# A change to a kernel

A Trainium2 kernel in Tile for eight cores. Each change is traced through the code before it is run; then its result is given, and at the end why.

## The inputs

From the reference program:

~~~python
kernel_name = 'mk_recurrent_d2_jaxref_r8_aeaab0'
~~~

The reference program's inputs, by name, type and shape, before any split over the cores:

~~~text
L0_attn_hidden_states: bfloat16 [2, 512, 256]
L0_attn_Wq: bfloat16 [256, 256]
L0_attn_Wk: bfloat16 [256, 64]
L0_attn_Wv: bfloat16 [256, 64]
L0_attn_Wo: bfloat16 [256, 256]
L0_ffn_w_gate_up: bfloat16 [2048, 256]
L0_ffn_w_down: bfloat16 [256, 1024]
L1_attn_W_in: bfloat16 [768, 256]
L1_attn_b_in: bfloat16 [768]
L1_attn_W_out: bfloat16 [256, 256]
L1_attn_b_out: bfloat16 [256]
L1_ffn_router_w: bfloat16 [256, 8]
L1_ffn_gate_w: bfloat16 [8, 256, 512]
L1_ffn_up_w: bfloat16 [8, 256, 512]
L1_ffn_down_w: bfloat16 [8, 512, 256]
~~~

## The kernel

This version passes the check below. Lines that stand in the diff are not repeated here, as marked.

~~~python
import numpy as np
import ml_dtypes
from concourse import mybir
import concourse.bass as bass
BF = mybir.dt.bfloat16
F32 = mybir.dt.float32
F16 = mybir.dt.float16
U32 = mybir.dt.uint32
# ... lines 9 to 14 stand in the diff
def _tables():
    f0 = 1.0 / THETA ** (np.arange(0, 8, 2, dtype=np.float32) / 8.0)
# ... lines 17 to 23 stand in the diff
    own = np.zeros((8, 128, 4 * 128 + 8), np.float32)
    for r in range(8):
        t = slice((r % 4) * 128, (r % 4) * 128 + 128)
        own[r, :, 0:128] = c1[t].T
        own[r, :, 128:256] = s1[t].T
        own[r, :, 256:384] = c1[t]
        own[r, :, 384:512] = s1[t]
        own[r, :, 512 + (r // 4) * 4: 516 + (r // 4) * 4] = 1.0
    cst = np.zeros((128, 128 + 8), np.float32)
    cst[:, 0:128] = np.eye(128)
    cst[:, 128:136] = np.arange(8)[None, :]
    bf = ml_dtypes.bfloat16
    return cs0, own.reshape(8 * 128, 520).astype(bf), cst.astype(bf)
def kernel(tc, ins, outs):
    nc = tc.nc
    V, A, G, T, S = nc.vector, nc.scalar, nc.gpsimd, nc.tensor, nc.sync
    cs0_np, own_np, cst_np = _tables()
    cs0_d = nc.inline_tensor(cs0_np, name="cs0_tab")
    own_d = nc.inline_tensor(own_np, name="own_tab")
    cst_d = nc.inline_tensor(cst_np, name="cst_tab")
# ... lines 44 to 75 stand in the diff
        for c in range(2):
            for g in (0, 1024):
# ... lines 78 to 95 stand in the diff
        for e in range(8):
# ... lines 97 to 351 stand in the diff
        qr = cp.tile([128, 2, 128], BF, name="qr")
# ... lines 353 to 399 stand in the diff
        V.tensor_tensor(out=fin[:], in0=yp[:], in1=g1[:], op=ALU.mult)
        res = cp.tile([128, 256], BF, name="res")
        V.tensor_tensor(out=res[:], in0=fin[:], in1=x1[:], op=ALU.add)
        every = cp.tile([128, 8, 256], BF, name="every")
        with tc.collective(replica_groups=[list(range(8))], shared_outs=[every[:]], sems=1) as cc:
            (recv,) = cc.sems
            inc = cc.remote_dma_broadcast_einops(every[:], res[:], remote_sem=recv, repeat="R p f -> S p R f")
            cc.wait_inc(recv, inc, acquire=[every[:]])
        S.dma_start(out=out.rearrange("b s d -> (b s) d").rearrange("(r p) f -> p r f", p=128), in_=every[:])
~~~

## The check

Each version is built for the chip and then run in the instruction-level simulator with its race detector on. The run must end, and the outputs must be finite and agree with the reference within bounds. A version can fail by a data race, a semaphore race, a deadlock, NaN or inf, wrong values, a read of memory that it has not written, or a refusal by the build. The simulator fills memory that was never written with NaN and refuses most reads of bytes that still belong to an earlier tile. Tile gives a tile its slot at its first write; tiles of one tag take their slots in the order in which the code first writes them, while other ready work may be reordered; a deadlock over slots is found when the kernel is built. The race detector takes semaphore waits and drains, with what follows from them, as order. Queue order serves between TensorE's matmuls and transposes, except in the row-tile case below; on another engine it does not order a compute instruction's write after an earlier compute instruction's read, whatever the distance. It also counts as data races, when nothing orders them, two engines on one PSUM bank and 32-partition quadrant, reads included; two matmuls from different row tiles of one tiling mode into one bank and quadrant; and two Pool instructions in which different Q7 cores both read or both write the same 16 partitions, the cores being counted from each operand's start partition. A wait on an engine's compute instruction covers its earlier compute instructions. Most reads of SBUF or PSUM bytes last written under another tensor's name are refused, padding included.

## Change 1, to the kernel above

~~~diff
--- before.py
+++ after.py
@@ -9,6 +9,7 @@
 ALU = mybir.AluOpType
 AX = mybir.AxisListType
 ACTF = mybir.ActivationFunctionType
+ENG = mybir.EngineType
 THETA = 10000.0
 def input_shard_spec():
     return {"L0_attn_hidden_states": ("core_a", None, None)}
@@ -17,7 +18,7 @@
     pos = np.arange(512, dtype=np.float32)
     ang = pos[:, None] * np.repeat(f0, 2)[None, :]
     sg8 = np.where(np.arange(8) % 2 == 0, -1.0, 1.0)[None, :]
-    cs0 = np.concatenate([np.cos(ang), np.sin(ang) * sg8], axis=1).astype(np.float32)
+    cs0 = np.concatenate([np.cos(ang), np.ones((512, 8)), np.sin(ang) * sg8], axis=1).astype(np.float32)
     f1 = 1.0 / THETA ** (np.arange(0, 128, 2, dtype=np.float32) / 128.0)
     a1 = pos[:, None] * np.repeat(f1, 2)[None, :]
     c1, s1 = np.cos(a1), np.sin(a1) * np.where(np.arange(128) % 2 == 0, -1.0, 1.0)[None, :]
@@ -44,32 +45,22 @@
     x = ins["L0_attn_hidden_states"][:, :, :].rearrange("b s d -> (b s) d")
     out = outs[0]
     with tc.sbuf_pool(name="c", bufs=1) as cp, tc.sbuf_pool(name="w", bufs=2) as wp, \
-            tc.psum_pool(name="ps", bufs=1) as pp:
-        def psS(shape, dt=F32, name="S"):
-            return pp.tile(shape, dt, name=name, tag="S", bufs=3)
-        def psT(shape, dt=F32, name="T"):
-            return pp.tile(shape, dt, name=name, tag="T", bufs=2)
-        def psM(shape, dt=F32, name="M"):
-            return pp.tile(shape, dt, name=name, tag="M", bufs=3)
-        pid = A.partition_id()
+            tc.psum_pool(name="ps", bufs=1) as pp, \
+            tc.manual_schedule(engines={ENG.PE, ENG.Activation, ENG.DVE, ENG.Pool, ENG.SP}):
+        bank = {"S": 3, "T": 2, "mp": 1, "gu": 1, "ops": 1}
+        def ps(tag, shape, dt=F32):
+            return pp.tile(shape, dt, name=tag, tag=tag, bufs=bank[tag])
         xb = cp.tile([128, 4, 256], BF, name="xb")
-        S.dma_start(out=xb[:], in_=x.rearrange("(a p) d -> p a d", p=128))
-        xo = cp.tile([128, 256], BF, name="xo")
-        A.dma_start(out=xo[:], in_=x[bass.ds((pid % 4) * 128, 128), :])
-        rpq = cp.tile([128, 16], F32, name="rpq")
-        A.dma_start(out=rpq[:], in_=cs0_d[bass.ds((pid % 4) * 128, 128), :])
-        own = cp.tile([128, 520], BF, name="own")
-        A.dma_start(out=own[:], in_=own_d[bass.ds(pid * 128, 128), :])
+        A.dma_start(out=xb[:], in_=x.rearrange("(a p) d -> p a d", p=128))
         xT = cp.tile([128, 2, 512], BF, name="xT")
         S.dma_start_transpose(out=xT[:], in_=x)
+        wx = cp.tile([128, 2, 544], BF, name="wx")
+        A.dma_start(out=wx[:, :, 0:64], in_=ins["L0_attn_Wk"].rearrange("(k p) c -> p k c", p=128))
+        A.dma_start(out=wx[:, :, 64:128], in_=ins["L0_attn_Wv"].rearrange("(k p) c -> p k c", p=128))
+        A.dma_start(out=wx[:, :, 160:416], in_=ins["L0_attn_Wq"].rearrange("(k p) c -> p k c", p=128))
         cst = cp.tile([128, 136], BF, name="cst")
         S.dma_start(out=cst[:], in_=cst_d[:, :])
-        wkv = cp.tile([128, 2, 128], BF, name="wkv")
-        S.dma_start(out=wkv[:, :, 0:64], in_=ins["L0_attn_Wk"].rearrange("(k p) c -> p k c", p=128))
-        S.dma_start(out=wkv[:, :, 64:128], in_=ins["L0_attn_Wv"].rearrange("(k p) c -> p k c", p=128))
-        wq = cp.tile([128, 2, 256], BF, name="wq")
-        S.dma_start(out=wq[:], in_=ins["L0_attn_Wq"].rearrange("(k p) c -> p k c", p=128))
-        rpk = cp.tile([128, 4, 16], F32, name="rpk")
+        rpk = cp.tile([128, 4, 24], F32, name="rpk")
         S.dma_start(out=rpk[:], in_=cs0_d[:, :].rearrange("(a p) c -> p a c", p=128))
         wguT = cp.tile([128, 2, 2048], BF, name="wguT")
         wgu = ins["L0_ffn_w_gate_up"]
@@ -78,18 +69,20 @@
                 S.dma_start_transpose(out=wguT[:, :, g + c * 512:g + c * 512 + 512], in_=wgu[g + c * 512:g + c * 512 + 512, :])
         wdT = cp.tile([128, 8, 256], BF, name="wdT")
         S.dma_start_transpose(out=wdT[:], in_=ins["L0_ffn_w_down"][:, :])
-        wo = cp.tile([128, 2, 256], BF, name="wo")
-        S.dma_start(out=wo[:], in_=ins["L0_attn_Wo"].rearrange("(k p) c -> p k c", p=128))
         winT = cp.tile([128, 2, 768], BF, name="winT")
         S.dma_start_transpose(out=winT[:], in_=ins["L1_attn_W_in"][:, :])
         woT = cp.tile([128, 2, 256], BF, name="woT")
         S.dma_start_transpose(out=woT[:], in_=ins["L1_attn_W_out"][:, :])
-        bpad = cp.tile([128, 1024 + 128], BF, name="bpad")
-        G.memset(bpad[:], 0.0)
+        wo = cp.tile([128, 2, 256], BF, name="wo")
+        S.dma_start(out=wo[:], in_=ins["L0_attn_Wo"].rearrange("(k p) c -> p k c", p=128))
+        bpad = cp.tile([1, 1024 + 128], BF, name="bpad")
         S.dma_start(out=bpad[0:1, 0:768], in_=ins["L1_attn_b_in"].rearrange("(o n) -> o n", o=1))
         S.dma_start(out=bpad[0:1, 768:1024], in_=ins["L1_attn_b_out"].rearrange("(o n) -> o n", o=1))
         rw = cp.tile([128, 2, 8], BF, name="rw")
         S.dma_start(out=rw[:], in_=ins["L1_ffn_router_w"].rearrange("(k p) e -> p k e", p=128))
+        pids = S.partition_id()
+        own = cp.tile([128, 520], BF, name="own")
+        S.dma_start(out=own[:], in_=own_d[bass.ds(pids * 128, 128), :])
         gw = [cp.tile([128, 2, 512], BF, name=f"gw{e}") for e in range(8)]
         uw = [cp.tile([128, 2, 512], BF, name=f"uw{e}") for e in range(8)]
         dw = [cp.tile([128, 4, 256], BF, name=f"dw{e}") for e in range(8)]
@@ -97,255 +90,374 @@
             S.dma_start(out=gw[e][:], in_=ins["L1_ffn_gate_w"][e].rearrange("(k p) i -> p k i", p=128))
             S.dma_start(out=uw[e][:], in_=ins["L1_ffn_up_w"][e].rearrange("(k p) i -> p k i", p=128))
             S.dma_start(out=dw[e][:], in_=ins["L1_ffn_down_w"][e].rearrange("(k p) i -> p k i", p=128))
+        pidp = T.partition_id()
+        pidv = V.partition_id()
         idb = cst[:, 0:128]
-        mhalf = cp.tile([128, 8], F32, name="mhalf")
-        G.memset(mhalf[:], -0.5)
-        onesb = cp.tile([128, 128], BF, name="onesb")
-        G.memset(onesb[:], 1.0)
-        kx = cp.tile([128, 4, 4, 64], BF, name="kx")
-        G.memset(kx[:], 0.0)
-        G.memset(kx[:, :, :, 48:49], 1.0)
+        meanw = cp.tile([128, 128], BF, name="meanw")
+        V.memset(meanw[:], 1.0 / 256)
+        onesb = cp.tile([1, 128], BF, name="onesb")
+        V.memset(onesb[:], 1.0)
+        mhalf = cp.tile([128, 4], F32, name="mhalf")
+        V.memset(mhalf[:], -0.5)
+        kx = cp.tile([128, 16, 64], BF, name="kx")
+        V.memset(kx[:], 0.0)
+        V.memset(kx[:, :, 48:49], 1.0)
         qx = cp.tile([128, 2, 4, 2, 64], BF, name="qx")
-        G.memset(qx[:], 0.0)
+        V.memset(qx[:], 0.0)
         negm = cp.tile([128, 8, 128], BF, name="negm")
-        G.memset(negm[:], 0.0)
+        V.memset(negm[:], 0.0)
         ve = cp.tile([128, 4, 4, 33], BF, name="ve")
-        G.memset(ve[:], 1.0)
-        def ln_stats(xt, n, name):
-            mv = wp.tile([128, n, 2], F32, name=name + "mv")
-            for i in range(n):
-                st = wp.tile([128, 6], F32, name=name + "st")
-                V.bn_stats(out=st[:], in_=xt(i))
-                V.bn_aggr(out=mv[:, i, :], in_=st[:])
-            rs = wp.tile([128, n], F32, name=name + "rs")
-            G.tensor_scalar(out=rs[:], in0=mv[:, :, 1], scalar1=1e-5, scalar2=None, op0=ALU.add)
-            G.tensor_tensor(out=rs[:], in0=rs[:], in1=mhalf[:, 0:n], op=ALU.pow)
-            return mv, rs
-        mvb, rsb = ln_stats(lambda i: xb[:, i, :], 4, "b")
-        mvo, rso = ln_stats(lambda i: xo[:], 1, "o")
-        nmr = cp.tile([128, 5], F32, name="nmr")
-        V.scalar_tensor_tensor(out=nmr[:, 0:4], in0=mvb[:, :, 0], scalar=-1.0, in1=rsb[:], op0=ALU.mult, op1=ALU.mult)
-        rsq = cp.tile([128, 1], F32, name="rsq")
-        V.tensor_scalar(out=rsq[:], in0=rso[:], scalar1=0.25, scalar2=None, op0=ALU.mult)
-        V.scalar_tensor_tensor(out=nmr[:, 4:5], in0=mvo[:, :, 0], scalar=-1.0, in1=rsq[:], op0=ALU.mult, op1=ALU.mult)
-        csp = psT([128, 384])
-        for k in range(2):
-            T.matmul(csp[:, 0:128], lhsT=onesb[:], rhs=wkv[:, k, :], start=k == 0, stop=k == 1)
-        for k in range(2):
-            T.matmul(csp[:, 128:384], lhsT=onesb[:], rhs=wq[:, k, :], start=k == 0, stop=k == 1)
-        tk = cp.tile([128, 4, 128], F32, name="tk")
+        V.memset(ve[:], 1.0)
+        dum = cp.tile([128, 8], F32, name="dum")
+        V.memset(dum[:], 0.0)
+        A.activation(dum[:, 0:4], dum[:, 4:8], ACTF.Exp)
+        for lo, n, b in ((128, 4, 0), (416, 16, 160)):
+            src = wx[:, :, b:b + n * 16].rearrange("p k (h d) -> p k h d", d=16)
+            dst = wx[:, :, lo:lo + n * 8].rearrange("p k (h d) -> p k h d", d=8)
+            for o in range(2):
+                for k in range(2):
+                    G.tensor_copy(dst[:, k, :, o:8:2], src[:, k, :, 1 - o:8:2])
+        ssq = cp.tile([128, 4], F32, name="ssq")
         for i in range(4):
-            A.activation(tk[:, i, :], csp[:, 0:128], ACTF.Copy, scale=nmr[:, i:i + 1])
-        tq = cp.tile([128, 256], F32, name="tq")
-        A.activation(tq[:], csp[:, 128:384], ACTF.Copy, scale=nmr[:, 4:5])
-        xop = psM([128, 2, 128], BF)
-        for k in range(2):
-            T.transpose(xop[:, k, :], xo[:, k * 128:(k + 1) * 128], idb)
-        xoT = cp.tile([128, 2, 128], BF, name="xoT")
-        A.copy(xoT[:], xop[:])
-        kvp = psS([128, 4, 128])
+            sqd = wp.tile([128, 256], BF, name="sqd")
+            A.activation(sqd[:], xb[:, i, :], ACTF.Square, scale=1.0 / 16, accum_out=ssq[:, i:i + 1])
+        mps = ps("gu", [128, 4])
         for i in range(4):
             for k in range(2):
-                T.matmul(kvp[:, i, :], lhsT=xT[:, k, i * 128:(i + 1) * 128], rhs=wkv[:, k, :], start=k == 0, stop=k == 1)
-        kvn = cp.tile([128, 4, 128], F32, name="kvn")
+                T.matmul(mps[:, i:i + 1], lhsT=xT[:, k, i * 128:(i + 1) * 128], rhs=meanw[:, 0:1], start=k == 0, stop=k == 1)
+        csk = ps("S", [128, 160])
+        csq = ps("S", [128, 384])
+        for k in range(2):
+            T.matmul(csk[:], lhsT=meanw[:], rhs=wx[:, k, 0:160], start=k == 0, stop=k == 1)
+        kvp = [ps("T", [128, 2, 160]) for _ in range(2)]
         for i in range(4):
-            V.scalar_tensor_tensor(out=kvn[:, i, :], in0=kvp[:, i, :], scalar=rsb[:, i:i + 1], in1=tk[:, i, :], op0=ALU.mult, op1=ALU.add)
-        qps = psS([128, 256])
-        for k in range(2):
-            T.matmul(qps[:], lhsT=xoT[:, k, :], rhs=wq[:, k, :], start=k == 0, stop=k == 1)
+            for k in range(2):
+                T.matmul(kvp[i // 2][:, i % 2, :], lhsT=xT[:, k, i * 128:(i + 1) * 128], rhs=wx[:, k, 0:160], start=k == 0, stop=k == 1)
+        for k in range(2):
+            T.matmul(csq[:], lhsT=meanw[:], rhs=wx[:, k, 160:544], start=k == 0, stop=k == 1)
+        qps = ps("S", [128, 384])
+        for k in range(2):
+            T.matmul(qps[:], lhsT=xT[:, k, bass.ds((pidp % 4) * 128, 128)], rhs=wx[:, k, 160:544], start=k == 0, stop=k == 1)
+        cs = cp.tile([128, 544], F32, name="cs")
+        A.activation(cs[:, 0:160], csk[:], ACTF.Copy, scale=256.0)
+        A.activation(cs[:, 160:544], csq[:], ACTF.Copy, scale=256.0)
+        sc = cp.tile([128, 4, 2], F32, name="sc")
+        V.tensor_scalar(out=sc[:, :, 1], in0=mps[:], scalar1=-1.0, scalar2=None, op0=ALU.mult)
+        m2 = cp.tile([128, 4], F32, name="m2")
+        V.scalar_tensor_tensor(out=m2[:], in0=sc[:, :, 1], scalar=-1.0, in1=sc[:, :, 1], op0=ALU.mult, op1=ALU.mult)
+        var = cp.tile([128, 4], F32, name="var")
+        V.scalar_tensor_tensor(out=var[:], in0=ssq[:], scalar=1e-5, in1=m2[:], op0=ALU.add, op1=ALU.add)
+        G.tensor_tensor(out=sc[:, :, 0], in0=var[:], in1=mhalf[:], op=ALU.pow)
+        kvu = cp.tile([128, 4, 160], F32, name="kvu")
+        for i in range(4):
+            V.scalar_tensor_tensor(out=kvu[:, i, :], in0=cs[:, 0:160], scalar=sc[:, i, 1:2], in1=kvp[i // 2][:, i % 2, :], op0=ALU.mult, op1=ALU.add)
+        so = cp.tile([128, 2], F32, name="so")
+        own_v = pidv % 4
+        V.tensor_copy(so[:].unsqueeze(1), sc[:, bass.ds(own_v, 1), :])
+        qu = cp.tile([128, 384], F32, name="qu")
+        V.scalar_tensor_tensor(out=qu[:], in0=cs[:, 160:544], scalar=so[:, 1:2], in1=qps[:], op0=ALU.mult, op1=ALU.add)
+        rk = cp.tile([128, 4, 24], F32, name="rk")
+        V.tensor_tensor(out=rk[:], in0=rpk[:], in1=sc[:, :, 0:1].broadcast_to([128, 4, 24]), op=ALU.mult)
+        rq = cp.tile([128, 24], F32, name="rq")
+        V.tensor_scalar(out=rq[:].unsqueeze(1), in0=rk[:, bass.ds(own_v, 1), :], scalar1=0.25, scalar2=None, op0=ALU.mult)
+        kn = cp.tile([128, 4, 4, 16], F32, name="kn")
+        ks = cp.tile([128, 4, 4, 8], F32, name="ks")
+        V.tensor_tensor(out=kn[:], in0=kvu[:, :, 0:64].rearrange("p t (v d) -> p t v d", d=16), in1=rk[:, :, 0:16].unsqueeze(2).broadcast_to([128, 4, 4, 16]), op=ALU.mult)
+        V.tensor_tensor(out=ks[:], in0=kvu[:, :, 128:160].rearrange("p t (v d) -> p t v d", d=8), in1=rk[:, :, 16:24].unsqueeze(2).broadcast_to([128, 4, 4, 8]), op=ALU.mult)
+        V.tensor_tensor(out=kn[:, :, :, 0:8], in0=kn[:, :, :, 0:8], in1=ks[:], op=ALU.add)
+        knf = kn[:].rearrange("p t v d -> p (t v) d")
+        A.copy(kx[:, :, 0:32].rearrange("p a (r d) -> p a r d", r=2), knf.unsqueeze(2).broadcast_to([128, 16, 2, 16]))
         qn = cp.tile([128, 16, 16], F32, name="qn")
-        V.scalar_tensor_tensor(out=qn[:].rearrange("p h d -> p (h d)"), in0=qps[:], scalar=rsq[:], in1=tq[:], op0=ALU.mult, op1=ALU.add)
-        kr = cp.tile([128, 4, 4, 8], F32, name="kr")
-        kr2 = cp.tile([128, 4, 4, 8], F32, name="kr2")
-        kv4 = kvn[:, :, 0:64].rearrange("p t (v d) -> p t v d", v=4)
-        for t in range(4):
-            rb = lambda a: a.unsqueeze(1).broadcast_to([128, 4, a.shape[-1]])
-            V.tensor_tensor(out=kr[:, t], in0=kv4[:, t, :, 0:8], in1=rb(rpk[:, t, 0:8]), op=ALU.mult)
-            G.tensor_tensor(out=kr2[:, t, :, 0:8:2], in0=kv4[:, t, :, 1:8:2], in1=rb(rpk[:, t, 8:16:2]), op=ALU.mult)
-            G.tensor_tensor(out=kr2[:, t, :, 1:8:2], in0=kv4[:, t, :, 0:8:2], in1=rb(rpk[:, t, 9:16:2]), op=ALU.mult)
-            V.tensor_tensor(out=kv4[:, t, :, 0:8], in0=kr[:, t], in1=kr2[:, t], op=ALU.add)
-        qr0 = cp.tile([128, 16, 8], F32, name="qr0")
-        qr2 = cp.tile([128, 16, 8], F32, name="qr2")
-        rq = lambda a: a.unsqueeze(1).broadcast_to([128, 16, a.shape[-1]])
-        V.tensor_tensor(out=qr0[:], in0=qn[:, :, 0:8], in1=rq(rpq[:, 0:8]), op=ALU.mult)
-        G.tensor_tensor(out=qr2[:, :, 0:8:2], in0=qn[:, :, 1:8:2], in1=rq(rpq[:, 8:16:2]), op=ALU.mult)
-        G.tensor_tensor(out=qr2[:, :, 1:8:2], in0=qn[:, :, 0:8:2], in1=rq(rpq[:, 9:16:2]), op=ALU.mult)
-        V.tensor_tensor(out=qn[:, :, 0:8], in0=qr0[:], in1=qr2[:], op=ALU.add)
-        A.copy(kx[:, :, :, 0:16], kv4)
-        G.tensor_copy(kx[:, :, :, 16:32], kx[:, :, :, 0:16])
-        V.tensor_tensor(out=kx[:, :, :, 32:48], in0=kv4, in1=kx[:, :, :, 0:16], op=ALU.subtract)
+        qs = cp.tile([128, 16, 8], F32, name="qs")
+        V.tensor_tensor(out=qn[:], in0=qu[:, 0:256].rearrange("p (h d) -> p h d", d=16), in1=rq[:, 0:16].unsqueeze(1).broadcast_to([128, 16, 16]), op=ALU.mult)
+        V.tensor_tensor(out=qs[:], in0=qu[:, 256:384].rearrange("p (h d) -> p h d", d=8), in1=rq[:, 16:24].unsqueeze(1).broadcast_to([128, 16, 8]), op=ALU.mult)
+        V.tensor_tensor(out=qn[:, :, 0:8], in0=qn[:, :, 0:8], in1=qs[:], op=ALU.add)
+        qxf = qx[:].rearrange("p a j u c -> p (a j) (u c)")
+        qv = [qn[:, vp * 8:vp * 8 + 8, :].rearrange("p (u j) d -> p j u d", u=2) for vp in range(2)]
         for vp in range(2):
-            qv = qn[:, vp * 8:vp * 8 + 8, :].rearrange("p (u j) d -> p j u d", u=2)
-            A.copy(qx[:, vp, :, :, 0:16], qv)
-            G.tensor_copy(qx[:, vp, :, :, 32:48], qx[:, vp, :, :, 0:16])
-            V.tensor_tensor(out=qx[:, vp, :, :, 16:32], in0=qv, in1=qx[:, vp, :, :, 0:16], op=ALU.subtract)
-        vv = kvn[:, :, 64:128].rearrange("p t (v d) -> p t v d", v=4)
-        A.copy(ve[:, :, :, 0:16], vv)
+            A.copy(qx[:, vp, :, :, 0:16], qv[vp])
+            A.copy(qx[:, vp, :, :, 32:48], qv[vp])
+        V.tensor_tensor(out=kx[:, :, 32:48], in0=knf, in1=kx[:, :, 0:16], op=ALU.subtract)
+        for vp in range(2):
+            V.tensor_tensor(out=qx[:, vp, :, :, 16:32], in0=qv[vp], in1=qx[:, vp, :, :, 0:16], op=ALU.subtract)
+        xo = cp.tile([128, 256], BF, name="xo")
+        V.tensor_copy(xo[:].unsqueeze(1), xb[:, bass.ds(own_v, 1), :])
+        xn = cp.tile([128, 256], F32, name="xn")
+        xh = cp.tile([128, 2, 256], BF, name="xh")
+        V.tensor_scalar(out=xn[:], in0=xo[:], scalar1=so[:, 1:2], scalar2=so[:, 0:1], op0=ALU.add, op1=ALU.mult)
+        G.tensor_copy(xh[:, 0, :], xn[:])
+        G.tensor_tensor(out=xh[:, 1, :], in0=xn[:], in1=xh[:, 0, :], op=ALU.subtract)
+        vn = cp.tile([128, 4, 64], F32, name="vn")
+        G.tensor_tensor(out=vn[:], in0=kvu[:, :, 64:128], in1=sc[:, :, 0:1].broadcast_to([128, 4, 64]), op=ALU.mult)
+        vv = vn[:].rearrange("p t (v d) -> p t v d", v=4)
+        G.tensor_copy(ve[:, :, :, 0:16], vv)
         G.tensor_tensor(out=ve[:, :, :, 16:32], in0=vv, in1=ve[:, :, :, 0:16], op=ALU.subtract)
         kT = cp.tile([128, 2, 512], BF, name="kT")
-        kxf = kx[:].rearrange("p t v c -> p t (v c)")
-        qxf = qx[:].rearrange("p a j u c -> p (a j) (u c)")
+        kxf = kx[:].rearrange("p (t v) c -> p t (v c)", v=4)
         qT = cp.tile([128, 8, 128], BF, name="qT")
         for vp in range(2):
-            ktp = psT([128, 512], BF)
+            ktp = ps("T", [128, 512], BF)
             for t in range(4):
                 T.transpose(ktp[:, t * 128:(t + 1) * 128], kxf[:, t, vp * 128:(vp + 1) * 128], idb)
             A.copy(kT[:, vp, :], ktp[:])
-            qtp = psS([128, 4, 128], BF)
+            qtp = ps("mp" if vp else "gu", [128, 4, 128], BF)
             for j in range(4):
                 T.transpose(qtp[:, j, :], qxf[:, vp * 4 + j, :], idb)
-            V.tensor_copy(qT[:, vp * 4:vp * 4 + 4, :], qtp[:])
-        xn = cp.tile([128, 256], F32, name="xn")
-        V.tensor_scalar(out=xn[:], in0=xo[:], scalar1=mvo[:, 0, 0:1], scalar2=rso[:, 0:1], op0=ALU.subtract, op1=ALU.mult)
-        xh = cp.tile([128, 2, 256], BF, name="xh")
-        G.tensor_copy(xh[:, 0, :], xn[:])
-        G.tensor_tensor(out=xh[:, 1, :], in0=xn[:], in1=xh[:, 0, :], op=ALU.subtract)
-        xhp = psM([128, 4, 128], BF)
+            (V.tensor_copy if vp == 0 else A.copy)(qT[:, vp * 4:vp * 4 + 4, :], qtp[:])
+        xhp = ps("ops", [128, 4, 128], BF)
         for u in range(2):
             for k in range(2):
                 T.transpose(xhp[:, u * 2 + k, :], xh[:, u, k * 128:(k + 1) * 128], idb)
         xhT = cp.tile([128, 4, 128], BF, name="xhT")
         A.copy(xhT[:], xhp[:])
-        h0 = cp.tile([128, 2, 8, 128], BF, name="h0")
-        hf = cp.tile([128, 8, 128], F32, name="hf")
-        for c in range(2):
-            gp = psM([128, 4, 128])
-            up = psM([128, 4, 128])
-            for p, base in ((gp, 0), (up, 1024)):
-                for b in range(4):
-                    o = base + (c * 4 + b) * 128
-                    for u in range(4):
-                        T.matmul(p[:, b, :], lhsT=wguT[:, u % 2, o:o + 128], rhs=xhT[:, u, :], start=u == 0, stop=u == 3)
-            sg = wp.tile([128, 4, 128], F32, name="sg")
-            A.activation(sg[:], gp[:], ACTF.Silu)
-            cc = slice(c * 4, c * 4 + 4)
-            V.tensor_tensor(out=hf[:, cc, :], in0=up[:], in1=sg[:], op=ALU.mult)
-            G.tensor_copy(h0[:, 0, cc, :], hf[:, cc, :])
-            G.tensor_tensor(out=h0[:, 1, cc, :], in0=hf[:, cc, :], in1=h0[:, 0, cc, :], op=ALU.subtract)
         q2 = cp.tile([128, 8, 128], BF, name="q2")
-        pT = [cp.tile([128, 4, 128], F16, name=f"pT{h}") for h in range(16)]
         atT = cp.tile([128, 2, 2, 128], BF, name="atT")
         rc = cp.tile([128, 16], F32, name="rc")
         af = cp.tile([128, 16, 16], F32, name="af")
         ah = cp.tile([128, 2, 2, 128], BF, name="ah")
-        for vp in range(2):
-            ops = psM([128, 8, 33])
-            for jj in range(2):
-                for j in (jj * 2, jj * 2 + 1):
-                    for u in range(2):
-                        sl = slice(64 * u, 64 * u + 64)
-                        sp = psS([128, 512])
-                        T.matmul(sp[:], lhsT=qT[sl, vp * 4 + j, :], rhs=kT[sl, vp, :], start=True, stop=True, tile_position=(64 * u, 0))
-                        V.tensor_reduce(out=negm[:, vp * 4 + j, 64 * u + 48:64 * u + 49], in_=sp[:], axis=AX.X, op=ALU.max, negate=True)
-                w0 = vp * 4 + jj * 2
-                mp = psT([128, 2, 128])
-                for i in range(2):
-                    T.matmul(mp[:, i, :], lhsT=idb, rhs=qT[:, w0 + i, :], start=True, stop=False)
-                    T.matmul(mp[:, i, :], lhsT=negm[:, w0 + i, :], rhs=idb, start=False, stop=True)
-                A.copy(q2[:, w0:w0 + 2, :], mp[:])
-                for j in (jj * 2, jj * 2 + 1):
-                    for u in range(2):
-                        sl = slice(64 * u, 64 * u + 64)
-                        h = u * 4 + j
-                        st = psT([128, 4, 128])
-                        for t in range(4):
-                            T.matmul(st[:, t, :], lhsT=kT[sl, vp, t * 128:(t + 1) * 128], rhs=q2[sl, vp * 4 + j, :], start=True, stop=True, tile_position=(64 * u, 0))
-                        A.activation(pT[vp * 8 + h][:], st[:], ACTF.Exp)
-                for j in (jj * 2, jj * 2 + 1):
-                    for u in range(2):
-                        h = u * 4 + j
-                        for t in range(4):
-                            T.matmul(ops[:, h, :], lhsT=pT[vp * 8 + h][:, t, :], rhs=ve[:, t, vp * 2 + u, :], start=t == 0, stop=t == 3)
+        h0 = cp.tile([128, 2, 8, 128], BF, name="h0")
+        sS, opsT, pT = {}, {}, {}
+        def strip(u):
+            return slice(64 * u, 64 * u + 64)
+        def Smm(w, u):
+            if w > 7:
+                return
+            sS[w, u] = ps("S", [128, 512])
+            T.matmul(sS[w, u][:], lhsT=qT[strip(u), w, :], rhs=kT[strip(u), w // 4, :], start=True, stop=True, tile_position=(64 * u, 0))
+        def mx(w, u):
+            if w > 7:
+                return
+            V.tensor_reduce(out=negm[:, w, 64 * u + 48:64 * u + 49], in_=sS[w, u][:], axis=AX.X, op=ALU.max, negate=True)
+        def aug(w):
+            if w > 7:
+                return
+            mp = ps("mp", [128, 128])
+            T.matmul(mp[:], lhsT=idb, rhs=qT[:, w, :], start=True, stop=False)
+            T.matmul(mp[:], lhsT=negm[:, w, :], rhs=idb, start=False, stop=True)
+            A.copy(q2[:, w, :], mp[:])
+        def st(w, u):
+            sp = ps("T", [128, 4, 128])
+            for t in range(4):
+                T.matmul(sp[:, t, :], lhsT=kT[strip(u), w // 4, t * 128:(t + 1) * 128], rhs=q2[strip(u), w, :], start=True, stop=True, tile_position=(64 * u, 0))
+            pT[w, u] = wp.tile([128, 4, 128], F16, name="pT", tag="pT", bufs=5)
+            A.activation(pT[w, u][:], sp[:], ACTF.Exp)
+        def pv(w, u):
+            if w < 0:
+                return
+            vp, j = w // 4, w % 4
+            if j == 0 and u == 0:
+                opsT[vp] = ps("ops", [128, 8, 33])
+            for t in range(4):
+                T.matmul(opsT[vp][:, u * 4 + j, :], lhsT=pT[w, u][:, t, :], rhs=ve[:, t, vp * 2 + u, :], start=t == 0, stop=t == 3)
+        def norm(vp):
+            o = opsT[vp]
             hs = slice(vp * 8, vp * 8 + 8)
-            V.reciprocal(rc[:, hs], ops[:, :, 32])
-            V.tensor_reduce(out=af[:, hs, :], in_=ops[:, :, 0:32].rearrange("p h (s d) -> p h d s", s=2), axis=AX.X, op=ALU.add)
+            V.reciprocal(rc[:, hs], o[:, :, 32])
+            V.tensor_reduce(out=af[:, hs, :], in_=o[:, :, 0:32].rearrange("p h (s d) -> p h d s", s=2), axis=AX.X, op=ALU.add)
             V.tensor_tensor(out=af[:, hs, :], in0=af[:, hs, :], in1=rc[:, hs].unsqueeze(2).broadcast_to([128, 8, 16]), op=ALU.mult)
             avf = af[:, hs, :].rearrange("p h d -> p (h d)")
-            V.tensor_copy(ah[:, vp, 0, :], avf)
-            V.tensor_tensor(out=ah[:, vp, 1, :], in0=avf, in1=ah[:, vp, 0, :], op=ALU.subtract)
-            tp = psT([128, 2, 128], BF)
+            E = V if vp else G
+            E.tensor_copy(ah[:, vp, 0, :], avf)
+            E.tensor_tensor(out=ah[:, vp, 1, :], in0=avf, in1=ah[:, vp, 0, :], op=ALU.subtract)
+        def normT(vp):
+            tp = ps("mp", [128, 2, 128], BF)
             for u in range(2):
                 T.transpose(tp[:, u, :], ah[:, vp, u, :], idb)
-            V.tensor_copy(atT[:, vp], tp[:])
-        s0 = psS([128, 256])
-        for vp in range(2):
-            for u in range(2):
-                T.matmul(s0[:], lhsT=atT[:, vp, u, :], rhs=wo[:, vp, :], start=vp + u == 0, stop=vp + u == 2)
-        f0 = psM([128, 256])
+            (V.tensor_copy if vp else A.copy)(atT[:, vp], tp[:])
+        gu = {}
+        def ffn_mm(n):
+            c, m = divmod(n, 16)
+            if m == 0:
+                gu[c] = ps("gu", [128, 4, 128])
+            s, u = divmod(m, 4)
+            o = (s // 2) * 1024 + (c * 2 + s % 2) * 128
+            T.matmul(gu[c][:, s, :], lhsT=wguT[:, u % 2, o:o + 128], rhs=xhT[:, u, :], start=u == 0, stop=u == 3)
+        def ffn_act(c):
+            th = wp.tile([128, 2, 128], F32, name="th")
+            A.activation(th[:], gu[c][:, 0:2, :], ACTF.Tanh, scale=0.5)
+            gs = wp.tile([128, 2, 128], F32, name="gs")
+            A.copy(gs[:], gu[c][:, 0:2, :])
+            V.scalar_tensor_tensor(out=th[:], in0=th[:], scalar=1.0, in1=gu[c][:, 2:4, :], op0=ALU.add, op1=ALU.mult)
+            hf = wp.tile([128, 2, 128], F32, name="hf")
+            G.tensor_tensor(out=hf[:], in0=th[:], in1=gs[:], op=ALU.mult)
+            cc = slice(c * 2, c * 2 + 2)
+            G.tensor_copy(h0[:, 0, cc, :], hf[:])
+            G.tensor_tensor(out=h0[:, 1, cc, :], in0=hf[:], in1=h0[:, 0, cc, :], op=ALU.subtract)
+        f0 = [None]
+        def down(c):
+            if c == 0:
+                f0[0] = ps("gu", [128, 256])
+            for b in (c * 2, c * 2 + 1):
+                for u in range(2):
+                    T.matmul(f0[0][:], lhsT=h0[:, u, b, :], rhs=wdT[:, b, :], start=u + b == 0, stop=u == 1 and b == 7)
+        Smm(0, 0)
+        Smm(0, 1)
+        Smm(1, 0)
+        mx(0, 0)
+        Smm(1, 1)
+        mx(0, 1)
+        aug(0)
+        Smm(2, 0)
+        nf = 0
+        for w in range(8):
+            mx(w + 1, 0)
+            st(w, 0)
+            Smm(w + 2, 1)
+            pv(w - 1, 0)
+            pv(w - 1, 1)
+            done = []
+            if 1 <= w <= 5:
+                for _ in range(13):
+                    if nf < 64:
+                        ffn_mm(nf)
+                        nf += 1
+                        if nf % 16 == 0:
+                            done.append(nf // 16 - 1)
+            if w == 4:
+                norm(0)
+            if w == 6:
+                normT(0)
+                s0 = None
+            mx(w + 1, 1)
+            aug(w + 1)
+            Smm(w + 3, 0)
+            st(w, 1)
+            for c in done:
+                ffn_act(c)
+            if w >= 6:
+                down((w - 6) * 2)
+                down((w - 6) * 2 + 1) if w == 6 else None
+        A.activation(dum[:, 0:4], dum[:, 4:8], ACTF.Silu)
+        pv(7, 0)
+        pv(7, 1)
+        norm(1)
+        down(3)
+        s0 = ps("S", [128, 256])
         for u in range(2):
-            for b in range(8):
-                T.matmul(f0[:], lhsT=h0[:, u, b, :], rhs=wdT[:, b, :], start=u + b == 0, stop=u * b == 7)
+            T.matmul(s0[:], lhsT=atT[:, 0, u, :], rhs=wo[:, 0, :], start=u == 0, stop=False)
         g0 = cp.tile([128, 256], F32, name="g0")
-        A.activation(g0[:], f0[:], ACTF.Silu)
+        A.activation(g0[:], f0[0][:], ACTF.Silu, scale=0.5)
+        normT(1)
+        for u in range(2):
+            T.matmul(s0[:], lhsT=atT[:, 1, u, :], rhs=wo[:, 1, :], start=False, stop=u == 1)
         x1 = cp.tile([128, 256], F32, name="x1")
         V.tensor_tensor(out=x1[:], in0=s0[:], in1=g0[:], op=ALU.mult)
         V.tensor_tensor(out=x1[:], in0=x1[:], in1=xo[:], op=ALU.add)
-        mv1, rs1 = ln_stats(lambda i: x1[:], 1, "l")
+        st1 = cp.tile([128, 6], F32, name="st1")
+        mv1 = cp.tile([128, 2], F32, name="mv1")
+        rs1 = cp.tile([128, 1], F32, name="rs1")
+        V.bn_stats(out=st1[:], in_=x1[:])
+        V.bn_aggr(out=mv1[:], in_=st1[:])
+        V.tensor_scalar(out=rs1[:], in0=mv1[:, 1:2], scalar1=1e-5, scalar2=None, op0=ALU.add)
+        G.tensor_tensor(out=rs1[:], in0=rs1[:], in1=mhalf[:, 0:1], op=ALU.pow)
+        xn1 = cp.tile([128, 256], BF, name="xn1")
+        V.tensor_scalar(out=xn1[:], in0=x1[:], scalar1=mv1[:, 0:1], scalar2=rs1[:], op0=ALU.subtract, op1=ALU.mult)
+        t1 = ps("mp", [128, 2, 128], BF)
+        for k in range(2):
+            T.transpose(t1[:, k, :], xn1[:, k * 128:(k + 1) * 128], idb)
+        x1T = cp.tile([128, 2, 128], BF, name="x1T")
+        A.copy(x1T[:], t1[:])
         xnf = cp.tile([128, 256], F32, name="xnf")
-        V.tensor_scalar(out=xnf[:], in0=x1[:], scalar1=mv1[:, 0, 0:1], scalar2=rs1[:, 0:1], op0=ALU.subtract, op1=ALU.mult)
-        xn1 = cp.tile([128, 256], BF, name="xn1")
-        A.activation(xn1[:], xnf[:], ACTF.Copy)
+        V.tensor_scalar(out=xnf[:], in0=x1[:], scalar1=mv1[:, 0:1], scalar2=rs1[:], op0=ALU.subtract, op1=ALU.mult)
         xl1 = cp.tile([128, 256], BF, name="xl1")
         V.tensor_tensor(out=xl1[:], in0=xnf[:], in1=xn1[:], op=ALU.subtract)
-        t1 = psT([128, 4, 128], BF)
-        for k in range(2):
-            T.transpose(t1[:, k, :], xn1[:, k * 128:(k + 1) * 128], idb)
-        x1T = cp.tile([128, 2, 128], BF, name="x1T")
-        V.tensor_copy(x1T[:], t1[:, 0:2])
-        t2 = psT([128, 2, 128], BF)
+        l1T = cp.tile([128, 2, 128], BF, name="l1T")
+        acc = cp.tile([128, 256], F32, name="acc")
+        mk = cp.tile([128, 8], F32, name="mk")
+        gps, ups, hhs = {}, {}, {}
+        def GU(e):
+            gps[e], ups[e] = ps("S", [128, 4, 128]), ps("T", [128, 4, 128])
+            for p, w in ((gps[e], gw[e]), (ups[e], uw[e])):
+                for b in range(4):
+                    for k in range(2):
+                        T.matmul(p[:, b, :], lhsT=w[:, k, b * 128:(b + 1) * 128], rhs=x1T[:, k, :], start=k == 0, stop=k == 1)
+            sg = wp.tile([128, 4, 128], BF, name="sg1")
+            A.activation(sg[:], gps[e][:], ACTF.Silu)
+            hhs[e] = wp.tile([128, 4, 128], BF, name="hh")
+            V.tensor_tensor(out=hhs[e][:], in0=ups[e][:], in1=sg[:], op=ALU.mult)
+        dop = {}
+        def D(e):
+            dop[e] = ps("gu" if e % 2 else "mp", [128, 256])
+            for b in range(4):
+                T.matmul(dop[e][:], lhsT=hhs[e][:, b, :], rhs=dw[e][:, b, :], start=b == 0, stop=b == 3)
+        def ACC(e):
+            if e == 0:
+                V.tensor_scalar(out=acc[:], in0=dop[e][:], scalar1=mk[:, 0:1], scalar2=None, op0=ALU.mult)
+            else:
+                V.scalar_tensor_tensor(out=acc[:], in0=dop[e][:], scalar=mk[:, e:e + 1], in1=acc[:], op0=ALU.mult, op1=ALU.add)
+        GU(0)
+        t2 = ps("mp", [128, 2, 128], BF)
         for k in range(2):
             T.transpose(t2[:, k, :], xl1[:, k * 128:(k + 1) * 128], idb)
-        l1T = cp.tile([128, 2, 128], BF, name="l1T")
         V.tensor_copy(l1T[:], t2[:])
-        kv = psS([128, 512])
+        kv = ps("ops", [128, 512])
         for k in range(2):
             T.matmul(kv[:], lhsT=x1T[:, k, :], rhs=winT[:, k, 256:768], start=k == 0, stop=False)
-        T.matmul(kv[:], lhsT=onesb[:], rhs=bpad[:, 256:768], start=False, stop=True)
-        lg = psM([128, 8])
+        T.matmul(kv[:], lhsT=onesb[:], rhs=bpad[0:1, 256:768], start=False, stop=True)
+        lg = ps("gu", [128, 8])
         for u, z in enumerate((x1T, l1T)):
             for k in range(2):
                 T.matmul(lg[:], lhsT=z[:, k, :], rhs=rw[:, k, :], start=u + k == 0, stop=u + k == 2)
+        lgs = cp.tile([128, 8], F32, name="lgs")
+        V.tensor_copy(lgs[:], lg[:])
+        mxv = cp.tile([128, 8], F32, name="mxv")
+        V.max(out=mxv[:], in_=lgs[:])
+        mi = cp.tile([128, 8], U32, name="mi")
+        V.max_index(out=mi[:], in_max=mxv[:], in_values=lgs[:])
+        mif = cp.tile([128, 1], F32, name="mif")
+        V.tensor_copy(mif[:], mi[:, 0:1])
+        pr = cp.tile([128, 1], F32, name="pr")
+        A.activation(pr[:], mxv[:, 0:1], ACTF.Tanh, scale=0.5)
         ksq = cp.tile([128, 256], BF, name="ksq")
         ss = cp.tile([128, 1], F32, name="ss")
         A.activation(ksq[:], kv[:, 0:256], ACTF.Square, accum_out=ss[:])
         vt = cp.tile([128, 256], BF, name="vt")
         A.copy(vt[:], kv[:, 256:512])
+        wb = cp.tile([128, 1], BF, name="wb")
         G.tensor_scalar(out=ss[:], in0=ss[:], scalar1=1e-24, scalar2=None, op0=ALU.max)
-        G.tensor_tensor(out=ss[:], in0=ss[:], in1=mhalf[:, 0:1], op=ALU.pow)
-        wb = cp.tile([128, 1], BF, name="wb")
-        G.tensor_copy(wb[:], ss[:])
+        G.tensor_tensor(out=wb[:], in0=ss[:], in1=mhalf[:, 0:1], op=ALU.pow)
+        GU(1)
+        V.tensor_scalar(out=pr[:], in0=pr[:], scalar1=0.5, scalar2=0.5, op0=ALU.mult, op1=ALU.add)
+        V.tensor_scalar(out=mk[:], in0=cst[:, 128:136], scalar1=mif[:], scalar2=pr[:], op0=ALU.is_equal, op1=ALU.mult)
+        D(0)
         vs = cp.tile([128, 128], BF, name="vs")
         vc = cp.tile([128, 128], BF, name="vc")
-        V.tensor_tensor(out=vs[:], in0=vt[:, 0:128], in1=own[:, 384:512], op=ALU.mult)
-        V.tensor_tensor(out=vc[:], in0=vt[:, 0:128], in1=own[:, 256:384], op=ALU.mult)
+        G.tensor_tensor(out=vs[:], in0=vt[:, 0:128], in1=own[:, 384:512], op=ALU.mult)
+        G.tensor_tensor(out=vc[:], in0=vt[:, 0:128], in1=own[:, 256:384], op=ALU.mult)
         p1 = cp.tile([128, 256], BF, name="p1")
         p2 = cp.tile([128, 128], BF, name="p2")
-        V.tensor_tensor(out=p1[:, 0:128], in0=kv[:, 0:128], in1=vc[:], op=ALU.mult)
+        ACC(0)
         V.tensor_tensor(out=p1[:, 128:256], in0=kv[:, 128:256], in1=vt[:, 128:256], op=ALU.mult)
         V.tensor_tensor(out=p2[:, 0:128:2], in0=kv[:, 1:128:2], in1=vs[:, 0:128:2], op=ALU.mult)
         V.tensor_tensor(out=p2[:, 1:128:2], in0=kv[:, 0:128:2], in1=vs[:, 1:128:2], op=ALU.mult)
-        aps = psM([128, 2])
+        V.tensor_tensor(out=p1[:, 0:128], in0=kv[:, 0:128], in1=vc[:], op=ALU.mult)
+        GU(2)
+        aps = ps("ops", [128, 2])
         T.matmul(aps[:, 0:1], lhsT=p1[:, 0:128], rhs=wb[:], start=True, stop=False)
         T.matmul(aps[:, 0:1], lhsT=p2[:], rhs=wb[:], start=False, stop=True)
         T.matmul(aps[:, 1:2], lhsT=p1[:, 128:256], rhs=wb[:], start=True, stop=True)
+        D(1)
         am = cp.tile([128, 2], F32, name="am")
         V.tensor_copy(am[:], aps[:])
+        ACC(1)
         aall = cp.tile([128, 8, 2], F32, name="aall")
         with tc.collective(replica_groups=[list(range(8))], shared_outs=[aall[:]], sems=1) as cc:
             (recv,) = cc.sems
             inc = cc.remote_dma_broadcast_einops(aall[:], am[:], remote_sem=recv, repeat="R p f -> S p R f")
             cc.wait_inc(recv, inc, acquire=[aall[:]])
-        asum = cp.tile([128, 2], F32, name="asum")
-        atmp = cp.tile([128, 8, 2], F32, name="atmp")
-        V.tensor_tensor(out=atmp[:], in0=aall[:], in1=own[:, 512:520].unsqueeze(2).broadcast_to([128, 8, 2]), op=ALU.mult)
-        V.tensor_reduce(out=asum[:], in_=atmp[:].rearrange("p r f -> p f r"), axis=AX.X, op=ALU.add)
         wqs = cp.tile([128, 2, 128], BF, name="wqs")
         G.tensor_copy(wqs[:, :, 0:128:2], winT[:, :, 1:128:2])
         G.tensor_copy(wqs[:, :, 1:128:2], winT[:, :, 0:128:2])
-        G.tensor_copy(bpad[:, 1024:1152:2], bpad[:, 1:128:2])
-        G.tensor_copy(bpad[:, 1025:1152:2], bpad[:, 0:128:2])
-        qq = psM([128, 3, 128])
-        for i, (w, b) in enumerate(((lambda k: winT[:, k, 0:128], bpad[:, 0:128]), (lambda k: winT[:, k, 128:256], bpad[:, 128:256]), (lambda k: wqs[:, k, :], bpad[:, 1024:1152]))):
+        G.tensor_copy(bpad[0:1, 1024:1152:2], bpad[0:1, 1:128:2])
+        G.tensor_copy(bpad[0:1, 1025:1152:2], bpad[0:1, 0:128:2])
+        GU(3)
+        D(2)
+        ACC(2)
+        GU(4)
+        D(3)
+        ACC(3)
+        qq = ps("S", [128, 3, 128])
+        for i, (w, b) in enumerate(((lambda k: winT[:, k, 0:128], bpad[0:1, 0:128]), (lambda k: winT[:, k, 128:256], bpad[0:1, 128:256]), (lambda k: wqs[:, k, :], bpad[0:1, 1024:1152]))):
             for k in range(2):
                 T.matmul(qq[:, i, :], lhsT=w(k), rhs=x1T[:, k, :], start=k == 0, stop=False)
             T.matmul(qq[:, i, :], lhsT=b, rhs=onesb[:], start=False, stop=True)
@@ -353,47 +465,31 @@
         qt = cp.tile([128, 2, 128], BF, name="qt")
         V.tensor_tensor(out=qt[:, 0, :], in0=qq[:, 0, :], in1=own[:, 0:128], op=ALU.mult)
         V.tensor_tensor(out=qt[:, 1, :], in0=qq[:, 2, :], in1=own[:, 128:256], op=ALU.mult)
-        V.tensor_copy(qr[:, 1, :], qq[:, 1, :])
+        A.copy(qr[:, 1, :], qq[:, 1, :])
         V.tensor_tensor(out=qr[:, 0, :], in0=qt[:, 0, :], in1=qt[:, 1, :], op=ALU.add)
-        lgs = cp.tile([128, 8], F32, name="lgs")
-        V.tensor_copy(lgs[:], lg[:])
-        mx = cp.tile([128, 8], F32, name="mx")
-        V.max(out=mx[:], in_=lgs[:])
-        mi = cp.tile([128, 8], U32, name="mi")
-        V.max_index(out=mi[:], in_max=mx[:], in_values=lgs[:])
-        mif = cp.tile([128, 1], F32, name="mif")
-        V.tensor_copy(mif[:], mi[:, 0:1])
-        pr = cp.tile([128, 1], F32, name="pr")
-        A.activation(pr[:], mx[:, 0:1], ACTF.Tanh, scale=0.5)
-        V.tensor_scalar(out=pr[:], in0=pr[:], scalar1=0.5, scalar2=0.5, op0=ALU.mult, op1=ALU.add)
-        mk = cp.tile([128, 8], F32, name="mk")
-        V.tensor_scalar(out=mk[:], in0=cst[:, 128:136], scalar1=mif[:], scalar2=pr[:], op0=ALU.is_equal, op1=ALU.mult)
-        acc = cp.tile([128, 256], F32, name="acc")
-        for e in range(8):
-            gp, up = psS([128, 4, 128]), psT([128, 4, 128])
-            for p, w in ((gp, gw[e]), (up, uw[e])):
-                for b in range(4):
-                    for k in range(2):
-                        T.matmul(p[:, b, :], lhsT=w[:, k, b * 128:(b + 1) * 128], rhs=x1T[:, k, :], start=k == 0, stop=k == 1)
-            sg = wp.tile([128, 4, 128], BF, name="sg1")
-            A.activation(sg[:], gp[:], ACTF.Silu)
-            hh = wp.tile([128, 4, 128], BF, name="hh")
-            V.tensor_tensor(out=hh[:], in0=up[:], in1=sg[:], op=ALU.mult)
-            op_ = psM([128, 256])
-            for b in range(4):
-                T.matmul(op_[:], lhsT=hh[:, b, :], rhs=dw[e][:, b, :], start=b == 0, stop=b == 3)
-            if e == 0:
-                V.tensor_scalar(out=acc[:], in0=op_[:], scalar1=mk[:, 0:1], scalar2=None, op0=ALU.mult)
-            else:
-                V.scalar_tensor_tensor(out=acc[:], in0=op_[:], scalar=mk[:, e:e + 1], in1=acc[:], op0=ALU.mult, op1=ALU.add)
+        GU(5)
+        D(4)
+        ACC(4)
+        GU(6)
+        D(5)
+        ACC(5)
+        asum = cp.tile([128, 2], F32, name="asum")
+        atmp = cp.tile([128, 8, 2], F32, name="atmp")
+        V.tensor_tensor(out=atmp[:], in0=aall[:], in1=own[:, 512:520].unsqueeze(2).broadcast_to([128, 8, 2]), op=ALU.mult)
+        V.tensor_reduce(out=asum[:], in_=atmp[:].rearrange("p r f -> p f r"), axis=AX.X, op=ALU.add)
         qa = cp.tile([128, 2, 128], BF, name="qa")
         for k in range(2):
             V.tensor_scalar(out=qa[:, k, :], in0=qr[:, k, :], scalar1=asum[:, k:k + 1], scalar2=None, op0=ALU.mult)
-        yp = psS([128, 256])
+        GU(7)
+        D(6)
+        ACC(6)
+        yp = ps("ops", [128, 256])
         T.matmul(yp[:], lhsT=idb, rhs=xn1[:], start=True, stop=False)
-        T.matmul(yp[:], lhsT=onesb[:], rhs=bpad[:, 768:1024], start=False, stop=False)
+        T.matmul(yp[:], lhsT=onesb[:], rhs=bpad[0:1, 768:1024], start=False, stop=False)
         for k in range(2):
             T.matmul(yp[:], lhsT=qa[:, k, :], rhs=woT[:, k, :], start=False, stop=k == 1)
+        D(7)
+        ACC(7)
         g1 = cp.tile([128, 256], F32, name="g1")
         A.activation(g1[:], acc[:], ACTF.Silu)
         fin = cp.tile([128, 256], F32, name="fin")
~~~

### Trace

1. The hunks in order.
 - Adds `ENG` and widens `cs0` to 24 columns with a block of ones.
 - Pools: wraps everything in `tc.manual_schedule` over PE, Activation, DVE, Pool and SP. PSUM tags become S 3, T 2, mp 1, gu 1, ops 1.
 - Loads: `wx` [128,2,544] replaces `wkv` and `wq`, `rpk` becomes [128,4,24], `bpad` becomes one partition, `own` moves to the SP queue, and the loads of `xo` and `rpq` go.
 - Constants and statistics: `meanw`, `onesb` [1,128], `mhalf`, `dum`, `ssq`, `mps`, `sc`, `var`.
 - Projections: `csk`, `csq`, `kvp`, `qps`, then `kvu`, `qu`, `kn`, `qn`, `vn`, `xo`.
 - The attention loop becomes a software pipeline of `Smm`, `mx`, `aug`, `st`, `pv`, `norm`, `normT`, with `ffn_mm`, `ffn_act` and `down` mixed in.
 - Layer 1: `GU`, `D`, `ACC` interleaved with the k/v part and the broadcast of `am`.

2. PSUM size. 3+2+1+1+1 = 8 banks of 2 KiB. The largest tiles are [128,512] F32, 2048 B. `csq` is 1536 B, each `kvp` 1280 B, `opsT` 8·33·4 = 1056 B. Each fits one bank, and eight is all that the Trainium skill's PSUM page gives.

3. Operands of the new preparation. Are the columns of `wx` all written before they are read? 0:64 and 64:128 come by DMA, 160:416 by DMA, 128:160 and 416:544 by `G.tensor_copy(dst[:, k, :, o:8:2], src[:, k, :, 1 - o:8:2])`. For heads 4 and 16 with 8 columns each that is 32 and 128 columns, so the 544 are covered. Pool touches only SBUF here. The variance is `ssq` (scale 1/16, squared and summed, so the mean square) + 1e-5 + `m2`, where `m2` is minus the squared mean: right. The `csk` scale of 256 undoes the 1/256 of `meanw`. Rows of `rk` 0:8 hold cos, 8:16 hold ones, 16:24 sin, times the reciprocal deviation, which matches `kn` (16 columns) and `ks` (8 columns).

4. The bias matmuls. `lhsT=onesb[:]` is [1,128] and `rhs=bpad[0:1, 256:768]` [1,512], contraction 1, both from partition 0. The memset is gone, but only row 0 is read and its columns are written by two DMAs and two Pool copies. Closed by the `bpad[0:1, ...]` slices.

5. Tag S, three slots. First writes: `csk`, `csq`, `qps`, then (0,0), (0,1), (1,0), (1,1), (2,0), (2,1)... (1,1) reuses the slot of (0,0), whose reader `mx(0, 0)` is written just before it. At w=0, `Smm(2,1)` needs (1,0), read by `mx(1,0)` before it; `Smm(3,0)` needs (1,1), read by `mx(1,1)` before it. At w=5, `Smm(7,1)` needs (6,0), read by `mx(6,0)`. Every reader precedes the next writer in the code. S closes.

6. Tags T, mp and ops. Each `st` is followed at once by its Exp, so T rotates; `aug` is followed by its copy. `normT(0)` at w=6 comes after `aug(6)` (written at w=5) and before `aug(7)`. `opsT[0]` is last written by `pv(3,1)` at w=4, read by `norm(0)` at w=4, and `opsT[1]` starts at w=5. `D(2)` in mp follows `ACC(0)`, and `D(3)` in gu follows `ACC(1)`. These close.

7. Tag gu, one slot, in the attention loop. Is `gu[0]` read before `gu[1]` is first written? `ffn_mm(n)` does `if m == 0: gu[c] = ps("gu", [128, 4, 128])` and then writes with a matmul. Up to thirteen calls run per w from 1 to 5.
 - w=1: n = 0..12, all `gu[0]`.
 - w=2: n = 13, 14, 15 finish `gu[0]`; nf becomes 16 and `done.append(0)`. The loop does not stop: n = 16..25 follow, and n=16 has m=0, so it takes `gu[1]`.
 - The readers of `gu[0]` are in `ffn_act(0)`, called by `for c in done: ffn_act(c)`, after `mx(3,1)`, `aug(3)`, `Smm(5,0)` and `st(2,1)` of the same trip.
 So the first write of `gu[1]` stands in the code before every read of `gu[0]`, in a tag of one slot.

8. Could that only mean a wait rather than a stop? The release of `gu[0]` depends on all its accessors, including the Tanh, the copy of `gs` and the `scalar_tensor_tensor`. On PE in code order: ..., matmul 15, matmul 16 (waits for the release), 17..25, `aug(3)`'s two matmuls, `Smm(5,0)`, the `st(2,1)` matmuls. On Activation: Exp of `st(2,0)`, `A.copy(q2[:, 3, :], mp[:])`, Exp of `st(2,1)`, then Tanh of `gu[0]`.
 - `A.copy(q2[:, 3, :])` needs the `aug(3)` matmuls, which sit behind matmul 16 on PE.
 - Matmul 16 needs the Tanh, which sits behind that copy on Activation.
 That is a cycle if each engine keeps code order.

9. Does anything let PE move past matmul 16? A free scheduler could run `aug(3)` first, as it is ready once `mx(3,0)` and `mx(3,1)` are done. But `tc.manual_schedule(engines={ENG.PE, ENG.Activation, ENG.DVE, ENG.Pool, ENG.SP})` names both engines of the cycle, and its plain meaning is that their order is the one written. The hand interleaving in the loop (thirteen FFN matmuls between `pv` and `aug`) makes sense only so. At run time neither queue would escape: the Trainium skill's TensorE page has matmuls start and complete in program order, and lets only weight loads be pulled ahead; its PSUM page calls the ScalarE queue strict FIFO.

10. Does the same recur? w=3: n = 26..38 crosses 32, so `gu[2]` starts before `ffn_act(1)`. w=4: 39..51 crosses 48, the same with `gu[3]`. w=5: 52..63 ends exactly at 64, so only there is the act called before the next tile (`f0`). Three places have the fault, the first at w=2.

11. Rest. `pT` has 5 slots: at `st(2,0)` the live ones are (1,0), (1,1) and (2,0), so five suffice. The two row tiles write different S or T banks. The tail `qq` in S follows the read of `gps[3]` inside `GU(3)`, and `aps` in ops follows all reads of `kv`. The `am` broadcast keeps its semaphore and its wait on `aall`. No other fault is found, and no operand of step 3 is refused by a printed rule.

12. Weighing. The slot cycle on gu at w=2 does not depend on timing: PE's matmul 16 and Activation's copy of `q2[:, 3, :]` hold each other. It is a cycle over slots, so the build should find it before any value is computed. The remaining doubt is whether `manual_schedule` truly fixes the order of PE and Activation; if it left PE free, the kernel could run through. Forecast: a deadlock.

Verdict before the run: it deadlocks (chance of passing: 10 in 100).

### Result

The version deadlocked.

~~~text
concourse.bass_interp.DeadlockException: Deadlock detected!
Tile gu_453 (needed by I-454, InstMatmult from kernel.py::274) is waiting for a slot of tag 'gu' (without tag= or offset=, a tile's tag is its name) of pool 'ps' (bufs=1); all of that tag's slots are held by gu_404.
If the tiles on a line above must be live at the same time, raise bufs= for their tag or give some of them another tag.
Core 0, ins I-455, InstMatmult from kernel.py::274 deadlocked waiting for instruction I-454, InstMatmult from kernel.py::274 to start in instruction I-455
Core 0, ins I-456, InstMatmult from kernel.py::274 deadlocked waiting for instruction I-455, InstMatmult from kernel.py::274 to start in instruction I-456
Core 0, ins I-461, InstMatmult from kernel.py::274 deadlocked waiting for instruction I-457, InstMatmult from kernels/tile_own_6
~~~

## Trying a fix

Steps 7 to 10 found this fault: `gu_453` is `gu[1]`, wanted by matmul I-454, while `gu_404`, `gu[0]`, holds the only slot; I-455 and I-456 queue behind. The message is cut before Activation's side. Sixteen calls per trip end each tile just before `ffn_act`, curing all three crossings.

~~~diff
--- before.py
+++ after.py
@@ -308,5 +308,5 @@
             done = []
             if 1 <= w <= 5:
-                for _ in range(13):
+                for _ in range(16):
                     if nf < 64:
                         ffn_mm(nf)
~~~

Trips w=1 to 4 now fill `gu[0]` to `gu[3]` whole, and `ffn_act(c)` closes each trip, so every reader precedes the next tile's first write; w=5 issues none, and `f0` at w=6 follows `ffn_act(3)`. No space is added. Recounting S, T, mp and ops shows no other cycle. The risk left is a hidden fault after the attention loop, such as the collective under a manual schedule, or a race; a pass is the likelier result. Chance of passing: 80 in 100.

The patched version passed the check.

The run confirms that sixteen calls per trip remove the stop; the patched version was not run on a chip. It cures the fault by changing the written order, and leaves the slots and `tc.manual_schedule` alone. It gives up the spreading of FFN matmuls into w=5, which now has none. Calling `ffn_act(nf // 16 - 1)` inside the inner loop, as soon as a tile is full, in place of the later call, is another place to mend; it was not tried. The crossings at w=3 and w=4 were not tested alone.

## Why change 1 failed

The deciding rule, from the message and the code: with one slot under a fixed order, no reader of the old tile may stand behind work on its engine that itself waits, directly or through other engines, for work behind the new tile's first write. Before the change, `gp` and `up` shared tag M with three slots, and their readers, the Silu and the multiply, were written right after their matmuls, ahead of the next pair.

On a chip. The build stops while the instructions are being ordered, so no program exists and nothing reaches a chip.

The trace in hindsight. The forecast was right, and by the right cause. Step 7 decided it, and step 8 closed the cycle through `aug(3)`. Recounted, the five ranges of n in steps 7 and 10 hold, as do the slot orders in steps 5 and 6. One word in step 3 is wrong: what it calls rows of `rk` are its columns. Step 11 says that the two row tiles write different S or T banks. For S that holds only within one `w`: by step 5, (1,1) takes the slot of (0,0), which is the other row tile, and what keeps the two apart is the read by `mx(0, 0)` between them.

Step 9 inferred from its name that `tc.manual_schedule` fixes the written order. The printed waits are between FFN matmuls of one tile and do not show where `aug(3)` stands. For both engines the order follows from the stop: had PE been free to run `aug(3)` and the `st(2, 1)` matmuls ahead of matmul 16, or Activation to run the Tanh and the copy to `gs` ahead of the `q2` copy, the slot could have been released.

The failing run stopped before the later crossings at w=3 and w=4; the patched version has no crossing left. Its pass also bears out step 11, which found no other fault.

To carry over. When work is spread by hand over a pipelined loop under a fixed schedule, run the counter trip by trip. In a one-slot tag, the plain safe order is to write every reader of the old tile before the call that first writes the next one. A reader written later closes a cycle where something ahead of it on its engine waits, directly or through other engines, for work behind that first write. With more slots the same holds for the tile whose slot is taken over.
